# A change to a kernel

A Trainium2 kernel in raw Bass. Each change is traced through the code before it is run; then its result is given, and at the end why.

## The inputs

From the reference program:

~~~python
kernel_name = 'mk_prb_d2_jaxref_r4_c7d531'
~~~

The reference program's inputs, by name, type and shape:

~~~text
L0_attn_hidden_states: float32 [4, 1024, 256]
L0_attn_alpha: float32 [1, 1, 256]
L0_attn_fc_w: float32 [256, 256]
L0_attn_fc_b: float32 [256]
L0_attn_fc_r_w: float32 [256, 256]
L0_attn_fc_r_b: float32 [256]
L0_attn_fc_i_w: float32 [256, 256]
L0_attn_fc_i_b: float32 [256]
L0_attn_fc_gate_w: float32 [256, 256]
L0_attn_fc_gate_b: float32 [256]
L0_attn_norm_w: float32 [256]
L0_attn_norm2_w: float32 [256]
L0_attn_mlp_gate_w: float32 [768, 256]
L0_attn_mlp_gate_b: float32 [768]
L0_attn_mlp_fc_w: float32 [768, 256]
L0_attn_mlp_fc_b: float32 [768]
L0_attn_out_w: float32 [256, 768]
L0_attn_out_b: float32 [256]
L0_ffn_fast_b: float32 [16, 16]
L0_ffn_w_fc: float32 [1024, 256]
L0_ffn_w_proj: float32 [256, 1024]
L0_ffn_u: float32 [1024, 16]
L0_ffn_v: float32 [16, 256]
L0_ffn_gate: float32 []
L1_attn_norm_w: float32 [256]
L1_attn_skip_w: float32 [512, 256]
L1_attn_in_w: float32 [512, 256]
L1_attn_conv_w: float32 [512, 4]
L1_attn_conv_b: float32 [512]
L1_attn_wd1: float32 [64, 512]
L1_attn_wd2: float32 [512, 64]
L1_attn_wd2_b: float32 [512]
L1_attn_wB: float32 [16, 512]
L1_attn_wC: float32 [16, 512]
L1_attn_A_log: float32 [512, 16]
L1_attn_W_D: float32 [512]
L1_attn_out_w: float32 [256, 512]
L1_ffn_gate_w: float32 [256, 8]
L1_ffn_gate_b: float32 [8]
L1_ffn_w1: float32 [8, 256, 2048]
L1_ffn_b1: float32 [8, 2048]
L1_ffn_w2: float32 [8, 1024, 256]
L1_ffn_b2: float32 [8, 256]
~~~

## The kernel

This version passes the check below. Parts that the changes do not touch are left out, as marked.

~~~python
from contextlib import ExitStack
import concourse.bass as bass
from concourse import mybir
P = 128
F32 = mybir.dt.float32
F32R = mybir.dt.float32r
BF16 = mybir.dt.bfloat16
I32 = mybir.dt.int32
U32 = mybir.dt.uint32
ALU = mybir.AluOpType
ACT = mybir.ActivationFunctionType
AX_X = mybir.AxisListType.X
NTOK = 4096
SEQ = 1024
D = 256
KD = D // P
T = 512
NCH = NTOK // T
CPS = SEQ // T
SUB = T // P
MLP = 768
KM = MLP // P
HID = 1024
KH = HID // P
RANK = 16
EPS_LN = 1e-5
EPS_RMS0 = 1e-6
EPS_RMS1 = 1e-5
BANKS = 8
# ... lines 30 to 36 left out
def identity(pool, tile, done):
    pool.memset(tile[:, :], 0.0).then_inc(done, 1)
    pool.wait_ge(done, 1)
    pool.affine_select(out=tile[:, :], in_=tile[:, :], compare_op=ALU.not_equal, fill=1.0, base=0,
                       pattern=[[-1, P]], channel_multiplier=1).then_inc(done, 1)
NE = 8
TOPK = 2
FF = 1024
KF = FF // P
NJ = NTOK // P
NPICK = TOPK * NJ
S = 256
NT = (NTOK * TOPK + NE * (S - 1)) // S
assert NT % 2 == 1
NSLOT = NT * S
TMAX = NTOK // S
FMS = 4
def layer0(nc, dram):
# ... lines 55 to 61 left out
    with ExitStack() as ctx:
        def sb(name, shape, dt=F32):
            return ctx.enter_context(nc.sbuf_tensor(name, shape, dt))
        def sem(name):
            return ctx.enter_context(nc.semaphore(name))
        bank = [ctx.enter_context(nc.psum_tensor(f"bank{i}", [P, T], F32)) for i in range(BANKS)]
# ... lines 68 to 150 left out
        s_s = sem("s_s")
        s_scan = sem("s_scan")
        s_carry = sem("s_carry")
        s_og = sem("s_og")
# ... lines 155 to 163 left out
        def wait_filled(eng, g, c):
            b, i = place[g]
            eng.wait_ge(filled[b], c * uses + (uses + i + 1))
        def wait_drained(eng, g, c):
            b, i = place[g]
            eng.wait_ge(drained[b], c * uses + (uses + i + 1))
        def wait_bank(pe, g, c):
            b, i = place[g]
            pe.wait_ge(drained[b], c * uses + (uses + i))
        def inc_filled(ins, g):
            ins.then_inc(filled[place[g][0]], 1)
        def inc_drained(ins, g):
            ins.then_inc(drained[place[g][0]], 1)
        def ps(g):
            return bank[place[g][0]]
        def rows(ap, c):
            return ap[bass.ds(c * T, T), :].rearrange("(s p) d -> p s d", p=P)
        w_loads = [(w_p, dram["w_p"]), (w_m, dram["w_m"]), (w_o[:], dram["w_o"]), (w_f, dram["w_f"]),
                   (w_j[:], dram["w_j"]), (vec[:], dram["vec0"]), (brow[:], dram["out_b"].to_broadcast([P, D])),
                   (gb[:], dram["gate_b"].to_broadcast([P, 8])), (gw[:], dram["gate_w"]),
                   (low_v[:], dram["low_v"]), (low_b[:], dram["low_b"]), (low_u, dram["low_u"]),
                   (low_g[:], dram["low_g"].to_broadcast([RANK, 1]))]
        weights_all = 16 * len(w_loads)
        def f32(ap):
            return ap.bitcast(F32)
# ... lines 189 to 215 left out
        def _(pool):
# ... lines 217 to 242 left out
            with pool.Fori(0, NCH) as c:
# ... lines 244 to 248 left out
                pool.wait_ge(xres_in, c * 16 + 16)
                pool.tensor_tensor(xres[:], xres[:], brow[:].rearrange("p (o d) -> p o d", o=1).to_broadcast([P, SUB, D]),
                                   ALU.add).then_inc(s_xb, 1)
                pool.wait_ge(s_st1, c * 9 + 9)
                row_scales(small1, mv1, s_pw1, c * 7, eps_rms1)
        @block.scalar
        def _(act):
# ... lines 256 to 264 left out
            def project(c):
                for k in range(KD):
                    wait_filled(act, f"XT{k}", c)
                    act.activation(xnTh[:, k], ps(f"XT{k}")[:], ACT.Copy).then_inc(s_xTh, 1)
                for name, dst, b, f in (("R", rT, "r_b", ACT.Sigmoid), ("I", iT, "i_b", ACT.Sigmoid),
                                        ("GA", gT, "gate_b", ACT.Gelu)):
                    for k in range(KD):
                        wait_filled(act, f"{name}{k}", c)
                        inc_drained(act.activation(dst[:, k], ps(f"{name}{k}")[:], f,
                                                   bias=vec[:, V0[b] + k:V0[b] + k + 1]), f"{name}{k}")
# ... lines 275 to 280 left out
            def relu(ms, c):
                for m in ms:
                    wait_filled(act, f"F{m}", c)
                    inc_drained(act.activation(fT[:, m], ps(f"F{m}")[:], ACT.Relu), f"F{m}")
            def decay(c):
                for k in range(KD):
                    wait_drained(act, f"R{k}", c)
                    if k == 0:
                        act.wait_ge(s_scan, (c + 1) * KD + KD)
                    act.activation(aT[:, k], rT[:, k], ACT.Exp, scale=ca[:, k:k + 1]).then_inc(s_a, 1)
            project(-1)
# ... lines 292 to 315 left out
        def _(dve):
            dve.memset(eps0[:], EPS_RMS0).then_inc(s_prep, 1)
            def statistics(src, st, mvt, done, base):
                for s in range(SUB):
                    dve.bn_stats(st[:, s], src[:, s]).then_inc(done, 1)
                dve.wait_ge(done, base + SUB)
                dve.tensor_copy(seen[:], st[:, :, 0]).then_inc(done, 1)
                for s in range(SUB):
                    dve.bn_aggr(mvt[:, s], st[:, s]).then_inc(done, 1)
            def centre(src, mvt, sm, done, normed, rms_normed):
                for s in range(SUB):
                    dve.tensor_scalar(normed[:, s], src[:, s], mvt[:, s, 0:1], sm[:, 1, s:s + 1],
                                      ALU.subtract, ALU.mult).then_inc(done, 1)
                    dve.tensor_scalar(rms_normed[:, s], src[:, s], mvt[:, s, 0:1], sm[:, 5, s:s + 1],
                                      ALU.subtract, ALU.mult).then_inc(done, 1)
            def next_rows(c):
                dve.wait_ge(x_in, c * 16 + 32)
                statistics(xt, stats, mv, s_st, c * 9 + 9)
                dve.wait_ge(s_st, c * 9 + 18)
                dve.wait_ge(s_pw, c * 7 + 14)
                centre(xt, mv, small, s_ln, xn, hn)
# ... lines 337 to 339 left out
            def step(ins, then_wait=True):
                ins.then_inc(s_prep, 1)
                n[0] += 1
                if then_wait:
                    dve.wait_ge(s_prep, n[0])
# ... lines 345 to 354 left out
            def ternary(parts, mean, scale, half_scale, ready):
                dve.wait_ge(p_prep, ready)
                step(dve.tensor_scalar(scale, mean, 1e-5, None, ALU.max))
                step(dve.tensor_scalar(half_scale, scale, 0.5, None, ALU.mult))
                for w, over, under in parts:
                    step(dve.tensor_tensor(over, w, half_scale, ALU.is_gt))
                    step(dve.scalar_tensor_tensor(out=under, in0=w, scalar=-1.0, in1=half_scale, op0=ALU.mult,
                                                  op1=ALU.is_gt))
                    step(dve.tensor_tensor(over, over, under, ALU.subtract))
                    step(dve.tensor_tensor(w, over, scale, ALU.mult))
# ... lines 365 to 379 left out
            def turned_h(c):
                for k in range(KD):
                    wait_filled(dve, f"HT{k}", c)
                    dve.tensor_copy(hTh[:, k], ps(f"HT{k}")[:]).then_inc(s_hTh, 1)
                for k in range(KD):
                    dve.wait_ge(s_hTh, c * KD + (KD + k + 1))
                    inc_drained(dve.tensor_tensor(hTl[:, k], ps(f"HT{k}")[:], f32(hTh[:, k]), ALU.subtract), f"HT{k}")
            def project(c):
                for k in range(KD):
                    dve.wait_ge(s_xTh, c * KD + (KD + k + 1))
                    inc_drained(dve.tensor_tensor(xnTl[:, k], ps(f"XT{k}")[:], f32(xnTh[:, k]), ALU.subtract), f"XT{k}")
                for k in range(KD):
                    wait_filled(dve, f"H{k}", c)
                    wait_drained(dve, f"I{k}", c)
                    inc_drained(dve.scalar_tensor_tensor(
                        out=tT[:, k], in0=ps(f"H{k}")[:], scalar=vec[:, V0["hs_b"] + k:V0["hs_b"] + k + 1],
                        in1=iT[:, k], op0=ALU.add, op1=ALU.mult), f"H{k}")
            def squares(c):
                for k in range(KD):
                    dve.wait_ge(s_a, c * KD + (KD + k + 1))
                    dve.tensor_tensor(qT[:, k], aT[:, k], aT[:, k], ALU.mult).then_inc(s_a2, 1)
                for k in range(KD):
                    wait_drained(dve, f"XT{k}", c)
                    dve.tensor_tensor(hs2[:, k], f32(xnTh[:, k]), f32(xnTl[:, k]), ALU.add).then_inc(s_xsum, 1)
            dve.sem_inc(s_scan, KD)
            dve.sem_inc(s_rinv, 1)
            dve.sem_inc(s_carry, 3)
            dve.sem_inc(xrT_out, 16)
            dve.sem_inc(x1p_out, 16)
            dve.sem_inc(xn1_out, 16)
            turned_h(-1)
            project(-1)
            squares(-1)
            dve.wait_ge(s_const, 8)
            with dve.Fori(0, NCH) as c:
# ... lines 415 to 418 left out
                for k in range(KD):
                    dve.wait_ge(s_s, c * KD + (k + 1))
                    dve.wait_ge(s_carry, c * 3 + 3)
                    dve.tensor_tensor_scan(oT[:, k], aT[:, k], tT[:, k], carry[:, k:k + 1],
                                           ALU.mult, ALU.add).then_inc(s_scan, 1)
                for k in range(KD):
                    dve.wait_ge(s_scan, c * KD + (KD + k + 1))
                    dve.tensor_scalar(carry[:, k:k + 1], oT[:, k, T - 1:T], keep[:, 0:1], None, ALU.mult).then_inc(s_carry, 1)
                dve.wait_ge(s_carry, c * 3 + 5)
# ... lines 428 to 482 left out
                inc_drained(dve.tensor_tensor(lg[:, bass.ds(c * SUB, SUB), :], ps("L")[:, 0:SUB * 8].rearrange("p (s e) -> p s e", e=8),
                                              gb[:].rearrange("p (o e) -> p o e", o=1).to_broadcast([P, SUB, 8]),
                                              ALU.add), "L")
        @block.tensor
        def _(pe):
# ... lines 488 to 512 left out
            for b in range(BANKS):
                skipped = sum(1 for p in range(first) if p % BANKS == b)
                pe.sem_inc(drained[b], skipped)
                pe.sem_inc(filled[b], skipped)
            def product(g, w, cols, rhs, nk, c, ready=None):
                wait_bank(pe, g, c)
                for k in range(nk):
                    if ready is not None:
                        ready(0, k)
                    mm(ps(g)[:], w[0][:, k, cols], rhs[0][:, k], start=(k == 0), stop=False)
                    mm(ps(g)[:], w[1][:, k, cols], rhs[0][:, k], start=False, stop=False)
                for k in range(nk):
                    if ready is not None:
                        ready(1, k)
                    last = mm(ps(g)[:], w[0][:, k, cols], rhs[1][:, k], start=False, stop=(k == nk - 1))
                inc_filled(last, g)
            def turn(g, src, k, c):
                wait_bank(pe, g, c)
                for s in range(SUB):
                    last = pe.transpose(ps(g)[:, s * P:(s + 1) * P], src[:, s, k * P:(k + 1) * P], ident[:])
                inc_filled(last, g)
            def project(c):
                def h_ready(part, k):
                    if part == 0:
                        pe.wait_ge(s_hTh, c * KD + (KD + k + 1))
                    else:
                        wait_drained(pe, f"HT{k}", c)
# ... lines 540 to 549 left out
            for p in range(after, len(order)):
                b = p % BANKS
                pe.wait_ge(drained[b], p // BANKS)
                pe.sem_inc(filled[b], 1)
                pe.sem_inc(drained[b], 1)
            with pe.Fori(0, NCH) as c:
                def x_ready(part, k):
                    if part == 0:
                        pe.wait_ge(s_xTh, c * KD + (k + 1))
                    else:
                        wait_drained(pe, f"XT{k}", c - 1)
                def h2_ready(part, k):
                    pe.wait_ge((s_h2h, s_h2l)[part], c * KD + (k + 1))
# ... lines 563 to 597 left out
                    turn(f"N{k}", xn1, k, c)
                for k in range(KD):
                    turn(f"Q{k}", xr1, k, c)
                wait_bank(pe, "L", c)
                for s in range(SUB):
                    for k in range(KD):
                        if s == 0:
                            wait_drained(pe, f"N{k}", c)
                        last = mm(ps("L")[:, s * 8:(s + 1) * 8], xn1T[:, k, s * P:(s + 1) * P], gw[:, k],
                                  start=(k == 0), stop=(k == KD - 1))
                inc_filled(last, "L")
LOWZ_STEP = 1 + 2 * KD + 3 + 1
PREP_STEPS = LOWZ_STEP + 2 * (2 + 4 * KD) + 2 + 4 * KH + 2 * KD
E_IN = 512
KE = E_IN // P
NST = 16
DR = 64
TAPS = 4
PAD = TAPS - 1
NSEQ = NTOK // SEQ
V1 = {}
_at = 0
for _name, _n in (("norm_w", KD), ("conv_w", KE * TAPS), ("conv_b", KE), ("dt_b", KE), ("A_log", KE * NST),
                  ("W_D", KE)):
    V1[_name] = _at
    _at += _n
NV1 = _at
def mamba(nc, dram):
    RING = 4
    NA = 4
    SCAN0 = NA * KE
    OUT = {0: "O0", 1: "O1"}
    ahead = {n: [] for n in range(NST)}
    for e in range(KE):
        ahead[2 + e].append(f"IN{e}")
        ahead[3 + e].append(f"SK{e}")
        ahead[10 + e // 2].append(f"DT{e}")
    ahead[8] = ["BC"]
    ahead[9] = ["DR"]
    def spread_at(n):
        return [(f"B{(n + 2) % NST}", n + 2 >= NST), (f"C{(n + 1) % NST}", n + 1 >= NST)]
    def listing(last):
        order = []
        for n in range(NST):
            order += [g for g, of_next in spread_at(n) if not (last and of_next)]
            if n in OUT:
                order += [OUT[n]]
            if not last:
                order += ahead[n]
        return order + (["Z0", "Z1"] if last else [])
    first = [g for n in range(NST) for g in ahead[n]] + ["B0", "C15", "B1", "C0"]
    place = {"first": {g: p for p, g in enumerate(first)}, "body": {g: p for p, g in enumerate(listing(False))},
             "last": {g: p for p, g in enumerate(listing(True))}}
    lead, per = len(first), len(listing(False))
    assert per % RING == 0 and all(lead + place["body"][g] - per == place["first"][g] for g in ("B0", "C15", "B1", "C0"))
    with ExitStack() as ctx:
        def sb(name, shape, dt=F32):
            return ctx.enter_context(nc.sbuf_tensor("m_" + name, shape, dt))
        def sem(name):
            return ctx.enter_context(nc.semaphore("m_" + name))
        ybank = [ctx.enter_context(nc.psum_tensor(f"m_y{e}", [P, T], F32)) for e in range(KE)]
        ring = [ctx.enter_context(nc.psum_tensor(f"m_ring{i}", [P, T], F32)) for i in range(RING)]
        w_si = sb("w_si", [P, KD, 2 * E_IN])
# ... lines 661 to 664 left out
        A = sb("A", [P, KE * NST])
# ... lines 666 to 668 left out
        xpad = [sb(f"xpad{h}", [P, KE, PAD + T]) for h in range(2)]
        cv = sb("cv", [P, KE, T])
        xs = [sb(f"xs{h}", [P, KE, T]) for h in range(2)]
        sk = [sb(f"sk{h}", [P, KE, T]) for h in range(2)]
        dl = [sb(f"dl{h}", [P, KE, T]) for h in range(2)]
        ux = [sb(f"ux{h}", [P, KE, T]) for h in range(2)]
        bc3 = [sb(f"bc3{h}", [3 * 2 * NST, T], BF16) for h in range(2)]
        bc2 = sb("bc2", [2 * NST, T], BF16)
        dr = sb("dr", [DR, T])
        z = sb("z", [P, KE, T])
        ez = sb("ez", [P, KE, T])
        bcr = ez[0:2 * NST, 0]
        dA = sb("dA", [P, NA, KE, T])
        bb = sb("bb", [P, 2, T])
        bx_hc = sb("bx_hc", [P, 4, KE, T])
        bx, hc = bx_hc[:, 0:2], bx_hc[:, 2:4]
        hh = sb("hh", [P, 1, KE, T])
        rows = bx_hc[:].rearrange("p a e t -> p (a e t)").rearrange("p (j d) -> p j d", d=D)
        dst = sb("dst", [P, NPICK], I32)
        carry = sb("carry", [P, NST, KE])
        y1 = ez
        mo = z[:, 0:SUB * D // T].rearrange("p e t -> p (e t)").rearrange("p (s d) -> p s d", d=D)
        filled = [sem(f"filled{i}") for i in range(RING)]
        drained = [sem(f"drained{i}") for i in range(RING)]
        w_in, xr_in, mo_out = sem("w_in"), sem("xr_in"), sem("mo_out")
        rows_in, picks_out = [sem(f"rows_in{c}") for c in range(NCH)], sem("picks_out")
        s_id, s_sel, s_pad, s_prep, s_A = sem("s_id"), sem("s_sel"), sem("s_pad"), sem("s_prep"), sem("s_A")
        s_xp, s_conv, s_xs, s_sk, s_bca, s_bcd = sem("s_xp"), sem("s_conv"), sem("s_xs"), sem("s_sk"), sem("s_bca"), sem("s_bcd")
        s_abs, s_ez, s_w, s_ln, s_dl, s_ux = (sem("s_abs"), sem("s_ez"), sem("s_w"), sem("s_ln"), sem("s_dl"),
                                              sem("s_ux"))
        s_exp, s_bx, s_scan, s_carry, s_y = sem("s_exp"), sem("s_bx"), sem("s_scan"), sem("s_carry"), sem("s_y")
        s_yf, s_y2, s_zero = sem("s_yf"), sem("s_y2"), sem("s_zero")
        block = ctx.enter_context(nc.Block())
        def spot(g, at):
            kind, i, h = at
            p = place[kind][g]
            if kind == "first":
                return p % RING, p // RING
            return (lead + p) % RING, i * (per // RING) + (lead + p) // RING
        def bank_of(g, at):
            return (place[at[0]][g] + (0 if at[0] == "first" else lead)) % RING
        def wait_filled(eng, g, at):
            b, k = spot(g, at)
            eng.wait_ge(filled[b], k + 1)
        def wait_drained(eng, g, at):
            b, k = spot(g, at)
            eng.wait_ge(drained[b], k + 1)
        def wait_bank(pe, g, at):
            b, k = spot(g, at)
            if not (isinstance(k, int) and k == 0):
                pe.wait_ge(drained[b], k)
        def inc(ins, sems, g, at):
            ins.then_inc(sems[bank_of(g, at)], 1)
        def tile_of(g, at):
            return ring[bank_of(g, at)]
        START = ("first", -1, 1)
        def before(at):
            return ("body", at[1] - 1, 1 - at[2])
        def at_of(at, g):
            return before(at) if g in ("B0", "B1", "C0") else at
        def program(eng, ahead_of, step, end):
            ahead_of(START, 0, 0, range(NST))
            def chunk(i, h, last):
                at = ("last" if last else "body", i, h)
                for n in range(NST):
                    step(at, i, h, n, last)
                    if n in OUT:
                        end(at, i, 1 - h, OUT[n])
                    if not last:
                        ahead_of(at, i + 1, 1 - h, [n])
            with eng.Fori(0, NSEQ - 1) as b:
                chunk(b * 2, 0, False)
                chunk(b * 2 + 1, 1, False)
            chunk(2 * NSEQ - 2, 0, False)
            chunk(2 * NSEQ - 1, 1, True)
            for g in ("Z0", "Z1"):
                end(("last", 2 * NSEQ - 1, 1), 2 * NSEQ, 1, g)
# ... lines 746 to 751 left out
            def load_rows(c):
                sp.dma_start(rows[:, c * SUB:(c + 1) * SUB],
                             dram["xn1"][c * T:(c + 1) * T, :].rearrange("(s p) d -> p s d", p=P)).then_inc(rows_in[c], 16)
# ... lines 755 to 759 left out
            def ahead_of(at, q, h, slots):
                if 6 in slots:
                    if not (isinstance(q, int) and q == 2 * NSEQ - 1):
                        wait_filled(sp, "SK3", at)
                        sp.dma_start(xr[:], dram["xrT"][bass.ds((q + 1) * P, P), :, :]).then_inc(xr_in, 16)
            def end(at, i, h, g):
                if g[1] == "0":
                    return
                wait_drained(sp, g[0] + "0", at)
                wait_drained(sp, g, at)
                sp.dma_start(dram["mo"][bass.ds(i * T, T), :].rearrange("(s p) d -> p s d", p=P), mo).then_inc(mo_out, 16)
            program(sp, ahead_of, lambda *_: None, end)
            sp.wait_ge(mo_out, 16 * (NCH + 1) + 16)
        @block.gpsimd
        def _(pool):
            identity(pool, ident, s_id)
            pool.memset(sel[:], 0.0).then_inc(s_sel, 1)
            pool.memset(xpad[0][:, :, 0:PAD], 0.0).then_inc(s_pad, 1)
            for j in range(3):
                pool.wait_ge(s_sel, j + 1)
                pool.affine_select(out=sel[:], in_=sel[:], compare_op=ALU.not_equal, fill=1.0, base=-2 * NST * j,
                                   pattern=[[-1, 2 * NST]], channel_multiplier=1).then_inc(s_sel, 1)
            pool.sem_inc(s_bx, 2)
            pool.memset(xs[1][:], 0.0).then_inc(s_zero, 1)
            pool.memset(sk[1][:], 0.0).then_inc(s_zero, 1)
            for c in range(NCH):
                pool.wait_ge(rows_in[c], 32 if c == 0 else 16)
                for j in range(c * SUB, (c + 1) * SUB):
                    for k in range(TOPK):
                        a = k * NJ + j
                        pool.indirect_dma_start(dram["xg"][:, :], bass.IndirectOffsetOnAxis(ap=dst[:, a:a + 1], axis=0),
                                                rows[:, j, :], None).then_inc(picks_out, 16)
            pool.wait_ge(picks_out, 16 * NPICK)
            def step(at, i, h, n, last):
                wait_drained(pool, f"B{n}", at_of(at, f"B{n}"))
                if n == 0:
                    pool.wait_ge(s_ux, i + 1)
                pool.wait_ge(s_scan, i * (NST * KE) + (SCAN0 + KE * (n - 1)))
                pool.tensor_tensor(bx[:, n % 2], ux[h][:], bb[:, n % 2:n % 2 + 1, :].to_broadcast([P, KE, T]),
                                   ALU.mult).then_inc(s_bx, 1)
            program(pool, lambda *_: None, step, lambda *_: None)
        @block.scalar
        def _(act):
            act.wait_ge(w_in, 16 * len(w_loads))
            act.activation(A[:], vec[:, V1["A_log"]:V1["A_log"] + KE * NST], ACT.Exp).then_inc(s_prep, 1)
            act.sem_inc(mo_out, 16)
            act.sem_inc(s_sk, 1)
            def b_row(i, n, at):
                wait_filled(act, f"B{n}", at)
                act.wait_ge(s_bx, i * NST + (n + 1))
                inc(act.activation(bb[:, n % 2], tile_of(f"B{n}", at)[:], ACT.Copy), drained, f"B{n}", at)
            def decays(i, h, n):
                if n == 0:
                    act.wait_ge(s_dl, i * 3 + 3)
                    act.wait_ge(s_A, 1)
                act.wait_ge(s_scan, i * (NST * KE) + (SCAN0 + KE * (n + 1 - NA)))
                for e in range(KE):
                    act.activation(dA[:, n % NA, e], dl[h][:, e], ACT.Exp,
                                   scale=A[:, e * NST + n:e * NST + n + 1]).then_inc(s_exp, 1)
            def ahead_of(at, q, h, slots):
                for n in slots:
                    for g in ahead[n]:
                        if g in ("BC", "DR"):
                            continue
                        e = int(g[2:])
                        wait_filled(act, g, at)
                        if g[:2] == "IN":
                            act.activation(xpad[h][:, e, PAD:PAD + T], tile_of(g, at)[:], ACT.Copy).then_inc(s_xp, 1)
                            if e == 0 and at[0] != "first":
                                act.wait_ge(s_dl, q * 3)
                            tap = V1["conv_w"] + e * TAPS + PAD
                            ins = act.activation(cv[:, e], tile_of(g, at)[:], ACT.Identity, scale=vec[:, tap:tap + 1],
                                                 bias=vec[:, V1["conv_b"] + e:V1["conv_b"] + e + 1])
                        elif g[:2] == "SK":
                            if e == 0 and at[0] != "first":
                                act.wait_ge(s_y2, q)
                            ins = act.activation(sk[h][:, e], tile_of(g, at)[:], ACT.Copy)
                        else:
                            if e == 0:
                                act.wait_ge(mo_out, q * 16 + 16)
                            ins = act.activation(z[:, e], tile_of(g, at)[:], ACT.Identity,
                                                 bias=vec[:, V1["dt_b"] + e:V1["dt_b"] + e + 1])
                        inc(ins, drained, g, at)
                    if n == 7:
                        wait_drained(act, "SK3", at)
                        act.wait_ge(s_conv, q * (KE * PAD) + (KE * PAD))
                        act.activation(xs[h][:], cv[:], ACT.Silu).then_inc(s_xs, 1)
                        act.activation(sk[h][:], sk[h][:], ACT.Silu).then_inc(s_sk, 1)
                    if n == 8:
                        wait_filled(act, "BC", at)
                        act.activation(bc3[h][0:2 * NST, :], tile_of("BC", at)[0:2 * NST, :], ACT.Copy).then_inc(s_bca, 1)
                    if n == 9:
                        wait_filled(act, "DR", at)
                        inc(act.activation(dr[:], tile_of("DR", at)[0:DR, :], ACT.Copy), drained, "DR", at)
                    if n == 10:
                        act.wait_ge(s_bcd, q * 3 + 3)
                        act.activation(bc3[h][2 * NST:4 * NST, :], bc2[:], ACT.Copy).then_inc(s_bca, 1)
                    if n == 11:
                        wait_drained(act, f"DT{KE - 1}", at)
                        act.activation(ez[:], z[:], ACT.Abs).then_inc(s_abs, 1)
                        act.wait_ge(s_abs, q + 1)
                        act.activation(ez[:], ez[:], ACT.Exp, scale=-1.0).then_inc(s_ez, 1)
                    if n == 12:
                        act.wait_ge(s_dl, q * 3 + 1)
                        act.activation(cv[:], cv[:], ACT.Ln).then_inc(s_ln, 1)
                if at[0] == "first":
                    for n in range(2):
                        b_row(0, n, START)
                    for n in range(2):
                        decays(0, 0, n)
            def step(at, i, h, n, last):
                if n < NST - 2:
                    decays(i, h, n + 2)
                elif not last:
                    decays(i + 1, 1 - h, n + 2 - NST)
                for g, of_next in spread_at(n):
                    if g[0] == "B" and not (last and of_next):
                        b_row(i + 1 if of_next else i, int(g[1:]), at)
            def end(at, i, h, g):
                j = int(g[1])
                if j == 0:
                    act.wait_ge(mo_out, i * 16 + 16)
                    act.wait_ge(s_dl, i * 3 + (0 if g == "Z0" else 3))
                wait_filled(act, g, at)
                inc(act.activation(mo[:, 2 * j:2 * j + 2], tile_of(g, at)[:].rearrange("p (s d) -> p s d", s=2),
                                   ACT.Copy), drained, g, at)
            program(act, ahead_of, step, end)
        @block.vector
        def _(dve):
            dve.wait_ge(s_prep, 1)
            dve.tensor_scalar(A[:], A[:], -1.0, None, ALU.mult).then_inc(s_A, 1)
            for k in range(KD):
                dve.tensor_scalar(w_si[:, k], w_si[:, k], vec[:, V1["norm_w"] + k:V1["norm_w"] + k + 1], None,
                                  ALU.mult).then_inc(s_prep, 1)
            dve.sem_inc(s_scan, SCAN0)
            for e in range(KE):
                dve.memset(ybank[e][:], 0.0).then_inc(s_zero, 1)
            dve.wait_ge(s_zero, 2 + KE)
            dve.wait_ge(s_pad, 1)
            def ahead_of(at, q, h, slots):
                for n in slots:
                    if 3 <= n < KE + 3:
                        e = n - 3
                        w = [vec[:, V1["conv_w"] + e * TAPS + k:V1["conv_w"] + e * TAPS + k + 1] for k in range(TAPS)]
                        base = q * (KE * PAD) + e * PAD
                        if h == 1:
                            dve.tensor_copy(xpad[1][:, e, 0:PAD], xpad[0][:, e, T:T + PAD]).then_inc(s_pad, 1)
                            dve.wait_ge(s_pad, (q - 1) * 2 + (e + 2))
                        wait_drained(dve, f"IN{e}", at)
                        for k in range(PAD):
                            if k > 0:
                                dve.wait_ge(s_conv, base + k)
                            dve.scalar_tensor_tensor(out=cv[:, e], in0=xpad[h][:, e, k:k + T], scalar=w[k], in1=cv[:, e],
                                                     op0=ALU.mult, op1=ALU.add).then_inc(s_conv, 1)
                    if n == 9:
                        dve.wait_ge(s_bca, q * 2 + 1)
                        inc(dve.tensor_tensor(bcr, tile_of("BC", at)[0:2 * NST, :], bc3[h][0:2 * NST, :], ALU.subtract),
                            drained, "BC", at)
                        dve.sem_inc(s_bcd, 1)
                        wait_drained(dve, "BC", at)
                        dve.tensor_copy(bc2[:], bcr).then_inc(s_bcd, 1)
                        dve.wait_ge(s_bcd, q * 3 + 2)
                        dve.tensor_tensor(bc3[h][4 * NST:6 * NST, :], bcr, bc2[:], ALU.subtract).then_inc(s_bcd, 1)
                    if n == 12:
                        dve.wait_ge(s_ez, q + 1)
                        dve.tensor_scalar(cv[:], ez[:], 1.0, None, ALU.add).then_inc(s_w, 1)
                        dve.wait_ge(s_w, q + 1)
                        dve.scalar_tensor_tensor(out=ez[:], in0=cv[:], scalar=-1.0, in1=ez[:], op0=ALU.add,
                                                 op1=ALU.subtract).then_inc(s_dl, 1)
                    if n == 13:
                        dve.wait_ge(s_ln, q + 1)
                        dve.tensor_tensor(ez[:], cv[:], ez[:], ALU.subtract).then_inc(s_dl, 1)
                        dve.wait_ge(s_dl, q * 3 + 2)
                        dve.scalar_tensor_tensor(out=dl[h][:], in0=z[:], scalar=0.0, in1=ez[:], op0=ALU.max,
                                                 op1=ALU.add).then_inc(s_dl, 1)
                    if n == 14:
                        dve.wait_ge(s_dl, q * 3 + 3)
                        dve.wait_ge(s_xs, q + 1)
                        dve.tensor_tensor(ux[h][:], dl[h][:], xs[h][:], ALU.mult).then_inc(s_ux, 1)
            def finish(i, h):
                dve.wait_ge(s_y, i * NST + 2)
                for e in range(KE):
                    dve.scalar_tensor_tensor(out=y1[:, e], in0=xs[h][:, e], scalar=vec[:, V1["W_D"] + e:V1["W_D"] + e + 1],
                                             in1=ybank[e][:], op0=ALU.mult, op1=ALU.add).then_inc(s_yf, 1)
                dve.wait_ge(s_yf, i * KE + KE)
                dve.wait_ge(s_sk, i + 1)
                dve.tensor_tensor(y1[:], y1[:], sk[h][:], ALU.mult).then_inc(s_y2, 1)
            def step(at, i, h, n, last):
                here = at_of(at, f"C{n}")
                if n == 0:
                    wait_drained(dve, f"C{NST - 1}", before(at))
                else:
                    wait_drained(dve, f"C{n - 1}", at_of(at, f"C{n - 1}"))
                if h == 0 and n > 0:
                    dve.wait_ge(s_carry, i * (NST // 2) + n)
                dve.wait_ge(s_bx, i * NST + (2 + n + 1))
                for e in range(KE):
                    dve.wait_ge(s_exp, i * (NST * KE) + (KE * n + e + 1))
                    if h == 1 and n == 0 and e == 0:
                        dve.wait_ge(s_carry, (i - 1) * (NST // 2) + NST)
                    dve.tensor_tensor_scan(hh[:, 0, e], dA[:, n % NA, e], bx[:, n % 2, e],
                                           0.0 if h == 0 else carry[:, n, e:e + 1], ALU.mult, ALU.add).then_inc(s_scan, 1)
                if n == 0:
                    finish(i, 1 - h)
                wait_filled(dve, f"C{n}", here)
                dve.wait_ge(s_scan, i * (NST * KE) + (SCAN0 + KE * (n + 1)))
                dve.wait_ge(s_y, i * NST + (n + 1))
                inc(dve.tensor_tensor(hc[:, n % 2], hh[:, 0],
                                      tile_of(f"C{n}", here)[:].rearrange("p (o t) -> p o t", o=1).to_broadcast([P, KE, T]),
                                      ALU.mult), drained, f"C{n}", here)
                if h == 0:
                    dve.tensor_copy(carry[:, n, :], hh[:, 0, :, T - 1]).then_inc(s_carry, 1)
            def end(at, i, h, g):
                if g == "Z0":
                    finish(i, h)
            program(dve, ahead_of, step, end)
        @block.tensor
        def _(pe):
            mm = pe.matmul
            pe.wait_ge(w_in, 16 * len(w_loads))
            pe.wait_ge(s_prep, 1 + KD)
            pe.wait_ge(s_id, 2)
            pe.wait_ge(s_sel, 4)
            pe.sem_inc(s_y, 2)
            def spread(g, q, h, at):
                n = int(g[1:]) + (NST if g[0] == "C" else 0)
                wait_bank(pe, g, at)
                if g == "B0":
                    pe.wait_ge(s_bca, q * 2 + 2)
                    pe.wait_ge(s_bcd, q * 3 + 3)
                inc(mm(tile_of(g, at)[:], sel[:, n:n + 1].to_broadcast([3 * 2 * NST, P]), bc3[h][:], start=True, stop=True), filled, g, at)
            def pieces(at, q, h, slots):
                for n in slots:
# ... lines 993 to 1013 left out
            def ahead_of(at, q, h, slots):
                if at[0] == "first":
                    pieces(at, q, h, slots)
                    for g in first[-4:]:
                        if g in ("B0", "B1", "C0"):
                            spread(g, q, h, at)
                            continue
                        wait_bank(pe, g, at)
                        pe.sem_inc(filled[bank_of(g, at)], 1)
                        pe.sem_inc(drained[bank_of(g, at)], 1)
            def step(at, i, h, n, last):
                for g, of_next in spread_at(n):
# ... lines 1026 to 1031 left out
                if not last:
                    pieces(at, i + 1, 1 - h, [n])
                here = at_of(at, f"C{n}")
                wait_drained(pe, f"C{n}", here)
                if n == 0:
# ... lines 1037 to 1040 left out
            def out_rows(at, i, g):
                j = int(g[1])
                if j == 0:
                    pe.wait_ge(s_y2, i + 1)
                wait_bank(pe, g, at)
                for s in (2 * j, 2 * j + 1):
                    for e in range(KE):
                        last = mm(tile_of(g, at)[:, (s % 2) * D:(s % 2 + 1) * D], y1[:, e, s * P:(s + 1) * P],
                                  w_out[:, e], start=(e == 0 and s % 2 == 0), stop=(e == KE - 1 and s % 2 == 1),
                                  skip_group_check=True)
                inc(last, filled, g, at)
            def end(at, i, h, g):
                if g[0] == "Z":
                    out_rows(at, i, g)
            program(pe, ahead_of, step, end)
def routing(nc, dram):
    with ExitStack() as ctx:
        def sb(name, shape, dt=F32):
            return ctx.enter_context(nc.sbuf_tensor("r_" + name, shape, dt))
        def sem(name):
            return ctx.enter_context(nc.semaphore("r_" + name))
        ps_before = ctx.enter_context(nc.psum_tensor("r_ps_before", [P, NPICK * NE], F32))
        ps_total = ctx.enter_context(nc.psum_tensor("r_ps_total", [P, NPICK * NE], F32))
# ... lines 1064 to 1066 left out
        pick = sb("pick", [P, TOPK, NJ])
        oh = sb("oh", [P, NPICK, NE])
        wts = sb("wts", [P, TOPK, NJ])
        ex = sb("ex", [P, 3, NJ])
# ... lines 1071 to 1074 left out
        io_t = sb("io_t", [1, NT])
        tot = sb("tot", [P, NE, NPICK])
        incl = sb("incl", [P, NE, NPICK])
        cmp = sb("cmp", [P, NE, TMAX])
        nt = sb("nt", [P, NE])
        tend = sb("tend", [P, NE])
        base = sb("base", [P, NE])
        onesrow = ones[:, 0:NPICK]
        before = sb("before", [P, NPICK, NE])
        dstf = sb("dstf", [P, NPICK])
        dst = sb("dst", [P, NPICK], I32)
        cmpt = sb("cmpt", [1, NT, NE])
        texf = sb("texf", [1, NT])
# ... lines 1088 to 1091 left out
        def _(pool):
            pool.memset(ones[:], 1.0).then_inc(s_c, 1)
            pool.wait_ge(s_c, 1)
            pool.affine_select(out=upper[:], in_=ones[:], compare_op=ALU.is_gt, fill=0.0, base=0, pattern=[[1, P]],
                               channel_multiplier=-1).then_inc(s_c, 1)
            pool.iota(io_e[:], pattern=[[1, NE]], base=0, channel_multiplier=0,
                      allow_small_or_imprecise_dtypes=True).then_inc(s_c, 1)
            pool.iota(io_m[:], pattern=[[S, TMAX]], base=0, channel_multiplier=0,
                      allow_small_or_imprecise_dtypes=True).then_inc(s_c, 1)
            pool.iota(io_t[:], pattern=[[1, NT]], base=0, channel_multiplier=0,
                      allow_small_or_imprecise_dtypes=True).then_inc(s_c, 1)
        @block.sync
        def _(sp):
            sp.dma_start(lg[:], dram["logits"]).then_inc(lg_in, 16)
            sp.wait_ge(s_d, D_STEPS)
            sp.dma_start(dram["dst"], dst[:]).then_inc(s_out, 16)
            sp.dma_start(dram["tex"], tex[:]).then_inc(s_out, 16)
            sp.dma_start(dram["wts"], wts[:].rearrange("p k j -> p (k j)")).then_inc(s_out, 16)
            sp.wait_ge(s_out, 48)
        @block.scalar
        def _(act):
            act.wait_ge(s_d, 2 * NJ + 1)
            act.activation(ex[:, 1], ex[:, 0], ACT.Exp).then_inc(s_ex, 1)
        @block.tensor
        def _(pe):
            pe.wait_ge(s_c, 5)
            pe.wait_ge(s_d, 2 * NJ + 1 + 1 + 1)
            r = oh[:].rearrange("p a e -> p (a e)")
            pe.matmul(ps_before[:], upper[:], r, start=True, stop=True).then_inc(s_mm, 1)
            pe.matmul(ps_total[:], ones[:], r, start=True, stop=True).then_inc(s_mm, 1)
        @block.vector
        def _(dve):
            n = [0]
            def step(ins, wait=True):
                ins.then_inc(s_d, 1)
                n[0] += 1
                if wait:
                    dve.wait_ge(s_d, n[0])
            def over(row, k):
                return row.rearrange("p (o n) -> p o n", o=1).to_broadcast([row.shape[0], k, row.shape[1]])
            dve.wait_ge(lg_in, 16)
            for j in range(NJ):
# ... lines 1134 to 1139 left out
            dve.wait_ge(s_c, 5)
            picks = pick[:].rearrange("p k (j o) -> p (k j) o", o=1).to_broadcast([P, NPICK, NE])
            step(dve.tensor_tensor(oh[:], picks, over(io_e[:], NPICK), ALU.is_equal))
            dve.wait_ge(s_ex, 1)
            step(dve.tensor_scalar(ex[:, 2], ex[:, 1], 1.0, None, ALU.add))
# ... lines 1145 to 1150 left out
            dve.wait_ge(s_d, n[0])
            step(dve.tensor_tensor(cmp[:], over(io_m[:], NE), incl[:, :, NPICK - 1:NPICK].to_broadcast([P, NE, TMAX]), ALU.is_lt))
            step(dve.tensor_reduce(nt[:], cmp[:], AX_X, ALU.add))
            step(dve.tensor_tensor_scan(tend[:], ones[:, 0:NE], nt[:], 0.0, ALU.mult, ALU.add))
# ... lines 1155 to 1157 left out
            step(dve.tensor_tensor(before[:], ps_before[:].rearrange("p (a e) -> p a e", e=NE),
                                   incl[:].rearrange("p e a -> p a e"), ALU.add))
            step(dve.tensor_tensor(before[:], before[:], over(base[:], NPICK), ALU.add))
            step(dve.tensor_tensor(before[:], before[:], oh[:], ALU.mult))
            step(dve.tensor_reduce(dstf[:], before[:], AX_X, ALU.add))
            step(dve.tensor_copy(dst[:], dstf[:]))
            step(dve.tensor_tensor(cmpt[:], io_t[:].rearrange("p (t o) -> p t o", o=1).to_broadcast([1, NT, NE]),
                                   over(tend[0:1, :], NT), ALU.is_ge))
            step(dve.tensor_reduce(texf[:], cmpt[:], AX_X, ALU.add))
# ... lines 1167 to 1169 left out
SPLITS = 2 * KF
D_STEPS = 2 * NJ + 3 + 3 + 1 + NE + 15
def experts(nc, dram):
    with ExitStack() as ctx:
        def sb(name, shape, dt=F32):
            return ctx.enter_context(nc.sbuf_tensor("e_" + name, shape, dt))
        def sem(name):
            return ctx.enter_context(nc.semaphore("e_" + name))
        NS = S // P
        HR = 4
        turned = [ctx.enter_context(nc.psum_tensor(f"e_turned{i}", [P, KD, S], F32)) for i in range(2)]
        hbank = [ctx.enter_context(nc.psum_tensor(f"e_h{i}", [P, 2, S], F32)) for i in range(HR)]
        obank = [ctx.enter_context(nc.psum_tensor(f"e_o{i}", [P, NS, D], F32)) for i in range(2)]
# ... lines 1183 to 1205 left out
        def f32(ap):
            return ap.bitcast(F32)
        def pairs(eng, tile):
            with eng.Fori(0, NT // 2) as g:
                tile(g * 2, g, 0, True)
                tile(g * 2 + 1, g, 1, True)
            tile(NT - 1, NT // 2, 0, False)
        def after(t, g, i):
            return t + 1, g + i, 1 - i
        def piece(w, m):
            return w[:].rearrange("p k (j n) -> p k j n", j=2)[:, :, :, m * P:(m + 1) * P]
        @block.gpsimd
        def _(pool):
            identity(pool, ident, s_id)
            pool.sem_inc(s_al, 2)
            def tile(t, g, i, follows):
                for m in range(KF):
                    pool.wait_ge(s_ah, t * KF + (m + 1))
                    pool.tensor_tensor(acl[i][:, m], ac[:, m % 2], f32(ach[i][:, m]), ALU.subtract).then_inc(s_al, 1)
            pairs(pool, tile)
        @block.sync
        def _(sp):
            sp.dma_start(tex[:], dram["tex"]).then_inc(tex_in, 16)
            sp.wait_ge(tex_in, 16)
            def load_weights(t, i):
                e = sp.value_load(tex[0:1, bass.ds(t, 1)], min_val=0, max_val=NE - 1)
                sp.wait_ge(s_wl, t * SPLITS + SPLITS)
                sp.wait_ge(tex_in, 16)
                sp.dma_start(w1[i][:], dram["w1"][bass.ds(e * P, P), :, :]).then_inc(w_in[i], 16)
                sp.dma_start(w2[i][:], dram["w2"][bass.ds(e * P, P), :, :]).then_inc(w_in[i], 16)
            def load_rows(t, i):
                e = sp.value_load(tex[0:1, bass.ds(t, 1)], min_val=0, max_val=NE - 1)
                sp.wait_ge(s_y, t + 1)
                sp.wait_ge(tex_in, 16)
                sp.dma_start(xg[i][:], dram["xg"][bass.ds(t * S, S), :].rearrange("(s p) d -> p s d", p=P)).then_inc(x_in[i], 16)
                sp.dma_start(b1[i][:], dram["b1"][bass.ds(e * P, P), :]).then_inc(small_in[i], 16)
                sp.dma_start(b2[i][:], dram["b2"][bass.ds(e, 1), :].to_broadcast([P, D])).then_inc(small_in[i], 16)
            def store(t, i):
                sp.wait_ge(s_y, t + 3)
                sp.dma_start(dram["yg"][bass.ds(t * S, S), :].rearrange("(s p) d -> p s d", p=P), yo[i][:]).then_inc(y_out[i], 16)
# ... lines 1246 to 1261 left out
            def high(t, g, i, m):
                if m == 0:
                    act.wait_ge(w_in[i], g * 32 + 32)
                    act.wait_ge(s_o, t + 1)
                act.activation(piece(w1h[i], m), piece(w1[i], m), ACT.Copy).then_inc(s_wh, 1)
                act.activation(w2h[i][:, m], w2[i][:, m], ACT.Copy).then_inc(s_wh, 1)
            def high_rows(t, i):
                act.wait_ge(s_turn, t + 1)
                act.activation(xTh[i][:], turned[i][:], ACT.Copy).then_inc(s_xT, 1)
            def tile(t, g, i, follows):
                for m in range(KF):
                    act.wait_ge(s_h, t * KF + (m + 1))
                    if m == 0:
                        act.wait_ge(small_in[i], g * 32 + 32)
                    act.wait_ge(s_ac, t * KF + (m + 1))
                    act.activation(sg[:, m % 2], hbank[m % HR][:, 1], ACT.Silu,
                                   bias=b1[i][:, KF + m:KF + m + 1]).then_inc(s_sg, 1)
                    if follows:
                        high(*after(t, g, i), m)
                if follows:
                    high_rows(t + 1, 1 - i)
# ... lines 1283 to 1287 left out
        def _(dve):
            dve.sem_inc(s_ac, 2)
            dve.sem_inc(s_o, 2)
            dve.sem_inc(s_y, 2)
            dve.sem_inc(s_wl, 2 * SPLITS)
            for i in range(2):
                dve.sem_inc(y_out[i], 16)
            def low(t, i, m):
                dve.wait_ge(s_wh, t * SPLITS + 2 * (m + 1))
                dve.tensor_tensor(piece(w1l[i], m), piece(w1[i], m), f32(piece(w1h[i], m)), ALU.subtract).then_inc(s_wl, 1)
                dve.tensor_tensor(w2l[i][:, m], w2[i][:, m], f32(w2h[i][:, m]), ALU.subtract).then_inc(s_wl, 1)
            def low_rows(t, i):
                dve.wait_ge(s_xT, t + 1)
                dve.tensor_tensor(xTl[i][:], turned[i][:], f32(xTh[i][:]), ALU.subtract).then_inc(s_xTl, 1)
            def tile(t, g, i, follows):
# ... lines 1303 to 1317 left out
                dve.tensor_tensor(yo[i][:], obank[i][:],
                                  b2[i][:].rearrange("p (o d) -> p o d", o=1).to_broadcast([P, NS, D]), ALU.add).then_inc(s_y, 1)
            for m in range(KF):
                low(0, 0, m)
# ... lines 1322 to 1327 left out
            def turn(t, g, i):
                pe.wait_ge(x_in[i], g * 16 + 16)
                if not (isinstance(t, int) and t < 2):
                    pe.wait_ge(s_xTl, t - 1)
                for k in range(KD):
                    for s in range(NS):
                        last = pe.transpose(turned[i][:, k, s * P:(s + 1) * P], xg[i][:, s, k * P:(k + 1) * P], ident[:])
                last.then_inc(s_turn, 1)
# ... lines 1336 to 1366 left out
def combine(nc, dram, out):
    with ExitStack() as ctx:
        def sb(name, shape, dt=F32):
            return ctx.enter_context(nc.sbuf_tensor("c_" + name, shape, dt))
        def sem(name):
            return ctx.enter_context(nc.semaphore("c_" + name))
        dst = sb("dst", [P, NPICK], I32)
        wts = sb("wts", [P, NPICK])
        ya = sb("ya", [P, NPICK, D])
        xa = sb("xa", [P, NJ, D])
        mo = sb("mo", [P, NJ, D])
# ... lines 1378 to 1383 left out
        def _(sp):
            sp.dma_start(dst[:], dram["dst"]).then_inc(small_in, 16)
            sp.dma_start(wts[:], dram["wts"]).then_inc(small_in, 16)
            for c in range(NCH):
                for tile, src in ((xa, dram["x1p"]), (mo, dram["mo"][T:, :])):
                    sp.dma_start(tile[:, c * SUB:(c + 1) * SUB], src[c * T:(c + 1) * T, :].rearrange("(s p) d -> p s d", p=P)).then_inc(x_in[c], 16)
            for c in range(NCH):
                sp.wait_ge(s_y2, (c + 1) * SUB)
                sp.dma_start(out[c * T:(c + 1) * T, :].rearrange("(s p) d -> p s d", p=P), xa[:, c * SUB:(c + 1) * SUB]).then_inc(out_done, 16)
            sp.wait_ge(out_done, 16 * NCH)
        @block.gpsimd
        def _(pool):
            pool.wait_ge(small_in, 32)
            for c in range(NCH):
                for j in range(c * SUB, (c + 1) * SUB):
                    for k in range(TOPK):
                        a = k * NJ + j
                        pool.indirect_dma_start(ya[:, a, :], None, dram["yg"][:, :],
                                                bass.IndirectOffsetOnAxis(ap=dst[:, a:a + 1], axis=0)).then_inc(yj[c], 16)
# ... lines 1403 to 1418 left out
def kernel(**inputs):
# ... lines 1420 to 1427 left out
    def blocks(w):
        return np.ascontiguousarray(w.reshape(-1, P, w.shape[1]).transpose(1, 0, 2))
    def cols(v):
        return np.ascontiguousarray(v.reshape(-1, P, v[0].size).transpose(1, 0, 2).reshape(P, -1))
# ... lines 1432 to 1458 left out
    dram = {n: nc.dram_tensor("in_" + n, v.shape, F32, kind="ExternalInput").ap() for n, v in arrays.items()}
    out = nc.dram_tensor("out", (NTOK, D), F32, kind="ExternalOutput").ap()
# ... lines 1461 to 1463 left out
def program(nc, dram, out):
    dram = dict(dram)
    for name, shape, dt in (("x1p", (NTOK, D), F32), ("xn1", (NTOK, D), F32), ("xrT", (NCH * P, KD, T), F32),
                            ("logits", (P, NJ, NE), F32), ("mo", (T + NTOK, D), F32), ("xg", (NSLOT, D), F32),
                            ("yg", (NSLOT, D), F32), ("dst", (P, NPICK), I32), ("tex", (1, NT), I32),
                            ("wts", (P, NPICK), F32)):
        dram[name] = nc.dram_tensor("scratch_" + name, shape, dt, kind="Internal").ap()
    layer0(nc, dram)
    routing(nc, dram)
    mamba(nc, dram)
    experts(nc, dram)
    combine(nc, dram, out)
~~~

## The check

Each version is built for the chip and then run in the instruction-level simulator with its race detector on. The run must end, and the outputs must be finite and agree with the reference within bounds. A version can fail by a data race, a semaphore race, a deadlock, NaN or inf, wrong values, a read of memory that it has not written, or a refusal by the build. The simulator fills memory that was never written with NaN and refuses most reads of bytes that still belong to an earlier tile.

## Change 1, to the kernel above

~~~diff
--- before.py
+++ after.py
@@ -626,6 +626,7 @@
     RING = 4
     NA = 4
     SCAN0 = NA * KE
+    HALF = KE // 2
     OUT = {0: "O0", 1: "O1"}
     ahead = {n: [] for n in range(NST)}
     for e in range(KE):
@@ -697,6 +698,7 @@
         s_abs, s_ez, s_w, s_ln, s_dl, s_ux = (sem("s_abs"), sem("s_ez"), sem("s_w"), sem("s_ln"), sem("s_dl"),
                                               sem("s_ux"))
         s_exp, s_bx, s_scan, s_carry, s_y = sem("s_exp"), sem("s_bx"), sem("s_scan"), sem("s_carry"), sem("s_y")
+        s_bx_top = sem("s_bx_top")
         s_yf, s_y2, s_zero = sem("s_yf"), sem("s_y2"), sem("s_zero")
         block = ctx.enter_context(nc.Block())
         def spot(g, at):
@@ -795,7 +797,7 @@
                 if n == 0:
                     pool.wait_ge(s_ux, i + 1)
                 pool.wait_ge(s_scan, i * (NST * KE) + (SCAN0 + KE * (n - 1)))
-                pool.tensor_tensor(bx[:, n % 2], ux[h][:], bb[:, n % 2:n % 2 + 1, :].to_broadcast([P, KE, T]),
+                pool.tensor_tensor(bx[:, n % 2, 0:HALF], ux[h][:, 0:HALF], bb[:, n % 2:n % 2 + 1, :].to_broadcast([P, HALF, T]),
                                    ALU.mult).then_inc(s_bx, 1)
             program(pool, lambda *_: None, step, lambda *_: None)
         @block.scalar
@@ -807,6 +809,7 @@
             def b_row(i, n, at):
                 wait_filled(act, f"B{n}", at)
                 act.wait_ge(s_bx, i * NST + (n + 1))
+                act.wait_ge(s_bx_top, i * NST + (n + 1))
                 inc(act.activation(bb[:, n % 2], tile_of(f"B{n}", at)[:], ACT.Copy), drained, f"B{n}", at)
             def decays(i, h, n):
                 if n == 0:
@@ -892,6 +895,7 @@
                 dve.tensor_scalar(w_si[:, k], w_si[:, k], vec[:, V1["norm_w"] + k:V1["norm_w"] + k + 1], None,
                                   ALU.mult).then_inc(s_prep, 1)
             dve.sem_inc(s_scan, SCAN0)
+            dve.sem_inc(s_bx_top, 2)
             for e in range(KE):
                 dve.memset(ybank[e][:], 0.0).then_inc(s_zero, 1)
             dve.wait_ge(s_zero, 2 + KE)
@@ -952,8 +956,16 @@
                     wait_drained(dve, f"C{n - 1}", at_of(at, f"C{n - 1}"))
                 if h == 0 and n > 0:
                     dve.wait_ge(s_carry, i * (NST // 2) + n)
+                wait_drained(dve, f"B{n}", at_of(at, f"B{n}"))
+                if n == 0:
+                    dve.wait_ge(s_ux, i + 1)
+                dve.wait_ge(s_scan, i * (NST * KE) + (SCAN0 + KE * (n - 1)))
+                dve.tensor_tensor(bx[:, n % 2, HALF:KE], ux[h][:, HALF:KE], bb[:, n % 2:n % 2 + 1, :].to_broadcast([P, HALF, T]),
+                                  ALU.mult).then_inc(s_bx_top, 1)
                 dve.wait_ge(s_bx, i * NST + (2 + n + 1))
                 for e in range(KE):
+                    if e == HALF:
+                        dve.wait_ge(s_bx_top, i * NST + (2 + n + 1))
                     dve.wait_ge(s_exp, i * (NST * KE) + (KE * n + e + 1))
                     if h == 1 and n == 0 and e == 0:
                         dve.wait_ge(s_carry, (i - 1) * (NST // 2) + NST)
~~~

### Trace

1. The diff, in order.
   - Hunk 1 adds `HALF = KE // 2`. `E_IN` is 512, so `KE` = 4 and `HALF` = 2.
   - Hunk 2 adds the semaphore `s_bx_top`.
   - Hunk 3 narrows the GpSimd product to `bx[:, n % 2, 0:HALF]`, with `ux` and the broadcast of `bb` cut to match.
   - Hunk 4 makes `b_row` on ScalarE wait on `s_bx_top` as well as `s_bx` before it overwrites `bb[:, n % 2]`.
   - Hunk 5 seeds `s_bx_top` with 2 on VectorE.
   - Hunk 6 puts the product for `bx[:, n % 2, HALF:KE]` on VectorE at the head of `step`, before the wait on `s_bx`, and adds a wait on `s_bx_top` at `e == HALF`.

2. Shapes and legality. The output and `ux[h][:, HALF:KE]` are [128, 2, 512], and `bb` is broadcast to `[P, HALF, T]`. All are fp32 in SBUF and start at partition 0, so the two SBUF inputs share a quadrant. The Trainium skill's Vector engine page ties its hang condition to two inputs that start in different quadrants, which is not the case here. Nothing touches PSUM, and no buffer grows. Closed.

3. Are the counts of `s_bx_top` right? The seed is 2. After step n of chunk i the value is 16i + 2 + n + 1.
   - `b_row(0, 0)` and `b_row(0, 1)` need 1 and 2, which the seed meets.
   - `b_row` for B2 at i=0 needs 3, which is step 0's product, the last reader of `bb[:, 0]`.
   - A middle trip, i=3, n=7: `b_row` needs 56, and step 5 gives 48+2+5+1 = 56.
   - Across a chunk, `b_row(i+1, 0)` needs 16i+17, which step 14 gives.
   - The last, i=7, n=15: it needs 128, and step 13 gives 112+16 = 128.

   Only VectorE increments this semaphore. Both halves' readers of `bb` are covered by the two waits.

4. Is the scan's input ready? For e = 0 and 1 the wait is `s_bx` at i*NST + (2 + n + 1), GpSimd's half. At e = 2 the wait is `s_bx_top` at the same number, which VectorE's own product of this step reaches. The explicit wait matters, because the skill's Vector engine page says the pipeline drain does not make a same-engine read-after-write safe. It is present.

5. Does the new product overwrite `bx` that an earlier scan still reads? It waits `s_scan` at 64i + 16 + 4(n-1). That is the value after step n-2's four scans, the last readers of the same parity. At i=0, n=0 the value is 12 against a seed of 16. Scan order is sound.

6. Are `ux` and `bb` written first? The waits `wait_drained(dve, f"B{n}", ...)` and `s_ux` at i+1 copy GpSimd's. The drained increment rides on the activation that writes `bb`. The next write of `ux[h]`, in VectorE's slot 14, comes after a scan wait on `s_bx_top` and on `s_bx` for the chunk that last read it. Closed.

7. Can the extra wait in `b_row` close a cycle? ScalarE in step n issues `decays` for n+2, then `b_row` for n+2, which needs VectorE's product of step n. That product needs B{n}, drained in ScalarE's step n-2, and VectorE's step n-1, whose `s_exp` values came from ScalarE's step n-3. It also needs VectorE's slot n-1, whose waits on ScalarE (`s_bca`, `s_ez`, `s_ln`, `s_xs` and IN{e} drained) are met by ScalarE slots no later than n-1, all queued before ScalarE's step n. At slot 12, ScalarE's `s_dl` wait needs VectorE's slot 12, and VectorE reaches it with B12 drained in ScalarE's step 10. C{n-1} is filled by TensorE before B{n+2}. TensorE's `step` and `pieces` are partly left out; the printed part shows no cycle.

8. What else owns the bytes of `bx`? The declaration is `bx, hc = bx_hc[:, 0:2], bx_hc[:, 2:4]`, and `rows = bx_hc[:].rearrange(...)` covers the same tensor: 4*4*512 = 8192 floats, that is 32 rows j of 256. `sp.dma_start(rows[:, c * SUB:(c + 1) * SUB], ...)` fills it and 64 indirect DMAs read `rows[:, j, :]` at the start of this layer. The new write `bx[:, 0, 2:4]` covers floats 1024 to 2047, that is rows j = 4 to 7, all of chunk c = 1.

9. What kept the old code safe? GpSimd issues `pool.wait_ge(picks_out, 16 * NPICK)` before its program, so its first `bx` write follows every scatter. VectorE's first write into this tensor was `hc`, after `dve.wait_ge(s_bx, 3)`. The seed `pool.sem_inc(s_bx, 2)` leaves the third increment to GpSimd's first product, so that wait carried `picks_out` over to VectorE.

10. Does the new product inherit that order at i=0, n=0? Its preceding waits, one by one:
    - C15 drained: TensorE's `pe.sem_inc(drained[...], 1)` in the first program, no scatter involved.
    - `s_carry`: skipped, since n is 0.
    - B0 drained: `b_row(0, 0)` needs `s_bx` at 1 and `s_bx_top` at 1, both met by seeds. GpSimd's seed stands above the scatter loop in its code.
    - `s_ux` at 1: VectorE's own slot 14, fed by ScalarE and TensorE from `xr`.
    - `s_scan` at 12: the seed.
    - Earlier, `s_zero` and `s_pad`: GpSimd memsets, all issued before the scatters, and VectorE's own memsets of `ybank`.

    None passes through `picks_out` or through `rows_in[1]`. The wait on `s_bx` that would carry it comes one instruction later.

11. Could the delay of the first chunk's preparation hide this? Convolution, Softplus and the rest take time, but elapsed time is no order. The skill's DMA page says that the ordering an author has is the completion semaphore. So VectorE's write of rows 4 to 7 is unordered both with SP's load of those rows and with the indirect DMAs that read them. Some SP lines (755 to 759) and TensorE lines are left out; no printed line puts `picks_out` on a path to VectorE before this write.

12. Later trips: step 1's write to `bx[:, 1, 2:4]` (rows 12 to 15) follows step 0's `s_bx` wait at 3 and is safe. Only the first product is exposed.

13. Weighing. Counts, shapes, scan order and progress hold. One fault stands: VectorE's first write to the upper half of `bx` aliases `rows` with nothing ordering it after the loads and scatters. A race detector that tracks order should report it even if the bytes happen to survive; if the timing is bad, wrong token rows would follow later. The forecast is a data race on `bx_hc` in the first step of `mamba`.

Verdict before the run: it fails with a data race (chance of passing: 6 in 100).

### Result

The version failed with a data race.

~~~text
RaceCondition: Single-core race (core 0)
WRITE(m_bx_hc) without proper synchronization with prior op READ(m_bx_hc) that updates m_picks_out to 160, but this WRITE only waited on m_picks_out >= 0. The prior op is SDMA packets on SWDGE queue 0 (qPoolDynamic) engines 0,1,2,3,4,5,6,7,8,9,10,11,12,13,14,15 (#9 on engine 0).
Prior Instruction I-1721 :  PL DMACopy out=[dt.float32@scratch_xg_set:[[256, 9984], [1, 256]]] in=[dt.float32@m_bx_hc_set+1024:[[8192, 128], [1, 256]], dt.int32@m_dst_set+36:[[64, 128], [1, 1]], R[Pool_last_index_1719]] queue=qPoolDynamic mode=Copy oob_is_err=True cce_op=AluOpType.bypass single_packet=False ant_dge_precooked=False  update:S[m_picks_out]+=16
Current Instruction I-3348 : DVE TensorTensor wait:S[m_s_scan]>=R[DVE_tmp_3345] out=[dt.float32@m_bx_hc_set+1024:[[8192, 128], [1, 1024]]] in=[dt.float32@m_ux0_set+1024:[[2048, 128], [1, 1024]], dt.float32@m_bb_set:[[1024, 128], [0, 2], [1, 512]]] op=AluOpType.mult  update:S[m_s_bx_top]++1
Prior Instruction Traceback:
  File 
~~~

## Trying a fix

Step 10 found this. The pending read at offset 1024 is the tenth scatter, `a` = 36 (row j = 4), reaching `m_picks_out` 160; the current write is VectorE's first upper-half product. VectorE must wait for all 64 scatters, 1024, after its START preparation.

~~~diff
--- before.py
+++ after.py
@@ -941,4 +941,6 @@
                         dve.wait_ge(s_xs, q + 1)
                         dve.tensor_tensor(ux[h][:], dl[h][:], xs[h][:], ALU.mult).then_inc(s_ux, 1)
+                        if at[0] == "first":
+                            dve.wait_ge(picks_out, 16 * NPICK)
             def finish(i, h):
                 dve.wait_ge(s_y, i * NST + 2)
~~~

The wait counts all 64 scatters, and GpSimd issued each after its `rows_in` wait, so loads and reads both precede VectorE's first `bx` write. It stands after `s_ux` is signalled and ahead of step 0, where VectorE already depended on the scatters through `s_bx`, so no new cycle is expected. Nothing increments `picks_out` afterwards. A second hidden fault is the remaining risk; the counts of `s_bx_top` recount correctly. Chance of passing: 92 in 100.

The patched version passed the check.

The pass confirms that waiting for `picks_out` removes the race and that the build runs to its end; the SP load was not tested apart, and the patched version was not run on a chip. It cures the fault and keeps the split product. It gives up any overlap of VectorE's first product with the scatters. "After its START preparation" is a choice: just ahead of that product in `step` would also serve.

## Why change 1 failed

The rule that decides is on the Trainium skill's DMA page: only a DMA's full completion count shows that it has landed, so an engine's write over bytes that a DMA reads must be ordered after that DMA's completion, for example by a wait on that count, its own engine's or one inherited through another engine's semaphore. Before the change, GpSimd's `pool.wait_ge(picks_out, 16 * NPICK)` gave it, and VectorE's first write there, `hc`, inherited it through `s_bx`. A chip has no such order either, so a late scatter could send wrong rows to `xg`; whether timing would expose it was not run.

The trace in hindsight. The forecast was right. Steps 8 to 10 decided it, and they hold: the alias with `rows`, the old cover through `s_bx`, and the new product's waits, none of which carries `picks_out`. The message confirms the scatter's read; the unordered SP load of the same rows, also claimed in step 11, is not named in it and remains likely.

Steps 7 and 11 lean on left-out TensorE and SP lines. The pass of the patched version settles step 7's doubt about a cycle for the simulator, since its waits on `s_bx_top` are unchanged.

To carry over. When a change moves part of a write to another engine, list every view of that tensor and check that the new engine's first write is ordered, by its own wait or through another engine's, after every earlier use of those bytes, DMAs included; the old engine's wait does not move with the write.
